# A change to a kernel

A Trainium2 kernel in raw Bass. Each change is traced through the code before it is run; then its result is given, and at the end why.

## The inputs

From the reference program:

~~~python
kernel_name = 'mk_seq_preln_d1_jaxref_r4_fe9ed5'
_drawn_inputs = setup_inputs
def setup_inputs(seed: int=0):
    np.random.seed(seed)
    _w = jnp.asarray
    def _L0_attn_setup():
        import jax, jax.numpy as jnp
        import numpy as np
        MODEL_DIM = 256
        NUM_HEADS = 16
        HEAD_DIM = MODEL_DIM // NUM_HEADS
        WINDOW_SIZE = 64
        BATCH = 1
        SEQ_LEN = 1024
        def local_causal_bias(seq_len, window_size, dtype):
            i = jnp.arange(seq_len)[:, None]
            j = jnp.arange(seq_len)[None, :]
            allowed = (j <= i) & (j > i - window_size)
            neg_inf = jnp.array(-jnp.inf, dtype=dtype)
            return jnp.where(allowed, jnp.array(0.0, dtype=dtype), neg_inf)
        key = jax.random.key(seed)
        k_h, k_q, k_k, k_v, k_o = jax.random.split(key, 5)
        s = 1.0 / np.sqrt(MODEL_DIM)
        hidden = jax.random.normal(k_h, (BATCH, SEQ_LEN, MODEL_DIM), dtype=jnp.float32)
        Wq = jax.random.normal(k_q, (MODEL_DIM, MODEL_DIM), dtype=jnp.float32) * s
        Wk = jax.random.normal(k_k, (MODEL_DIM, MODEL_DIM), dtype=jnp.float32) * s
        Wv = jax.random.normal(k_v, (MODEL_DIM, MODEL_DIM), dtype=jnp.float32) * s
        Wo = jax.random.normal(k_o, (MODEL_DIM, MODEL_DIM), dtype=jnp.float32) * s
        return {'hidden': hidden, 'Wq': Wq, 'Wk': Wk, 'Wv': Wv, 'Wo': Wo}
    _L0_attn_in = _L0_attn_setup()
    def _L0_ffn_setup():
        import jax, jax.numpy as jnp
        import numpy as np
        EPS = 1e-05
        def _quantize(W):
            gamma = jnp.mean(jnp.abs(W))
            return jnp.clip(jnp.round(W / (gamma + EPS)), -1.0, 1.0)
        key = jax.random.key(seed)
        k_x, k_w1, k_b1, k_w2, k_b2 = jax.random.split(key, 5)
        n_embd = 256
        d_ff = 4 * n_embd
        B, S = (4, 1024)
        bound1 = 1.0 / np.sqrt(n_embd)
        bound2 = 1.0 / np.sqrt(d_ff)
        x = jax.random.normal(k_x, (B, S, n_embd), dtype=jnp.float32)
        W1 = jax.random.uniform(k_w1, (d_ff, n_embd), jnp.float32, -bound1, bound1)
        b1 = jax.random.uniform(k_b1, (d_ff,), jnp.float32, -bound1, bound1)
        W2 = jax.random.uniform(k_w2, (n_embd, d_ff), jnp.float32, -bound2, bound2)
        b2 = jax.random.uniform(k_b2, (n_embd,), jnp.float32, -bound2, bound2)
        return {'x': x, 'W1': W1, 'b1': b1, 'W2': W2, 'b2': b2}
    _L0_ffn_in = _L0_ffn_setup()
    _d = {'L0_attn_hidden': _L0_attn_in['hidden'], 'L0_attn_Wq': _L0_attn_in['Wq'], 'L0_attn_Wk': _L0_attn_in['Wk'], 'L0_attn_Wv': _L0_attn_in['Wv'], 'L0_attn_Wo': _L0_attn_in['Wo'], 'L0_ffn_W1': _L0_ffn_in['W1'], 'L0_ffn_b1': _L0_ffn_in['b1'], 'L0_ffn_W2': _L0_ffn_in['W2'], 'L0_ffn_b2': _L0_ffn_in['b2']}
    _x0 = _d['L0_attn_hidden']
    _d['L0_attn_hidden'] = jax.random.normal(jax.random.fold_in(jax.random.key(seed), 1), (4, 2048, 256), dtype=_x0.dtype)
    del _x0
    return _d
def setup_inputs(seed=0):
    import zlib
    import numpy as np
    out = dict(_drawn_inputs(seed))
    spreads = {}
    factors = {'L0_ffn_b1': 22.137, 'L0_ffn_b2': 64.0}
    for name, (base, spread) in spreads.items():
        noise = np.random.default_rng([zlib.crc32(name.encode()), seed]).standard_normal(out[name].shape)
        drawn = base * np.exp(spread * noise) if base else spread * noise
        out[name] = jnp.asarray(drawn.astype(out[name].dtype))
    for name, factor in factors.items():
        out[name] = (out[name] * factor).astype(out[name].dtype)
    return out
~~~

## The kernel

This version passes the check below. Parts that the changes do not touch are left out, as marked.

~~~python
import concourse.bass as bass
from concourse import mybir
from contextlib import ExitStack
TOK, D, F = 8192, 256, 1024
CH = 512
NCH = TOK // CH
PER_BATCH = 2048 // CH
NQ = NCH * 16
NEG = -1e30
BIG = 61440.0
NX = 6
PARTS = ((0, 0), (1, 0), (0, 1))
WS = 256.0
# ... lines 14 to 31 stand in the diff
    c += first
    return c if r == 0 and 0 <= c < NCH else None
def stage_a(n, pos):
    return chunk_at(n, pos, 1)
def norm_at(n, pos, front):
    c = stage_a(n, pos)
    return 1 + front.index(n) if n in front else c if c == 0 or c and c > len(front) else None
# ... lines 39 to 54 left out
def _turns():
# ... lines 56 to 61 left out
    for i, p in enumerate((A_T[0], A_T[1], A_Q[0], A_K[0], A_V[0], A_V[1], A_Q[1], A_K[1])):
        pos["A", i] = p
    order = [(V_LATE if (stage, c, name) == ("A", 1, 4) else 16 * (c + (1 if stage == "C" else -1)) + p, stage == "A", i, stage, c, name)
             for c in range(NCH) for i, ((stage, name), p) in enumerate(pos.items())]
    turn, holder, nxt = {}, {}, 0
# ... lines 67 to 74 stand in the diff
    split = [key for key in names if key[1][0] in "tf"]
    return turn, {key: i for i, key in enumerate(names)}, {key: i for i, key in enumerate(split)}
TURN, USE, SPLIT = _turns()
def build(nc, x_d, wq_d, wk_d, wv_d, wo_d, w1_d, b1_d, w2_d, b2_d, identf_d, maskf_d, smask_d, kmask_d, out_d):
    f32, f16, b16 = mybir.dt.float32, mybir.dt.float16, mybir.dt.bfloat16
    ALU, ACT, AX = mybir.AluOpType, mybir.ActivationFunctionType, mybir.AxisListType
    x_t = x_d.rearrange("b s d -> (b s) d").rearrange("(c t p) d -> c p t d", p=128, t=4)
    out_t = out_d.rearrange("b s d -> (b s) d").rearrange("(c t p) d -> c p t d", p=128, t=4)
    with ExitStack() as ctx:
        def sb(name, shape, dt):
            return ctx.enter_context(nc.sbuf_tensor(name, shape, dt))
        def sem(name):
            return ctx.enter_context(nc.semaphore(name))
        identf = sb("identf", [128, 128], f32)
# ... lines 89 to 92 left out
        ones = sb("ones", [128, 256], f16)
# ... lines 94 to 97 left out
        fold = [sb(f"fold{i}", [128, 128], f16) for i in range(4)]
        identh = sb("identh", [128, 128], f16)
        bp = sb("bp", [128, F + D], f16)
        xs = [sb(f"x{i}", [128, 4, D], f32) for i in range(NX)]
        xnA = sb("xnA", [128, 4, D], f32)
        xnC = sb("xnC", [128, 2, D], f32)
# ... lines 104 to 113 left out
        shiftA = [sb(f"shiftA{i}", [128, 4], f32) for i in range(2)]
        shiftC = [sb(f"shiftC{i}", [128, 2], f32) for i in range(2)]
        rstdA = [sb(f"rstdA{i}", [128, 4], f32) for i in range(2)]
        rstdC = [sb(f"rstdC{i}", [128, 2], f32) for i in range(2)]
        qst = [sb(f"qs{t}", [128, 2, CH], f16) for t in range(2)]
        kst = [[sb(f"kst{b}{t}", [128, 2, 64 + CH], f16) for t in range(2)] for b in range(2)]
        qbd = [sb(f"qbd{t}", [128, 2, 4, 128, 4], f16) for t in range(2)]
        qm = sb("qm", [128, 2, 4, 128, 4], f16)
        ks = [sb(f"k{g}", [128, 1 + g // 2, 64 + CH], f16) for g in range(4)]
        kw = [sb(f"kw{g}", [128, 16, 96], f16) for g in range(2)]
# ... lines 124 to 132 left out
        th = [sb(f"th{i}", [128, 1600], f16) for i in range(2)]
        tl = [sb(f"tl{i}", [128, 1600], f16) for i in range(2)]
        osum = sb("osum", [128, 2, CH], f32)
        ohalf = sb("ohalf", [64, CH], f32)
        oT = [sb(f"oT{p}", [128, 2, CH], f16) for p in "hl"]
        hT = [sb(f"hT{p}", [128, 8, CH // 2], f16) for p in "hl"]
        gpart = sb("gpart", [128, 2, 2], f32)
# ... lines 140 to 143 left out
        banks = [ctx.enter_context(nc.psum_tensor(f"ps{i}", [128, 512], f32)) for i in range(8)]
        sbank, pvbank, cbank = banks[0:3], banks[3], banks[6:8]
        d_x = [sem(f"d_x{i}") for i in range(NX)]
# ... lines 147 to 152 stand in the diff
        d_p, d_r = ([sem(f"{n}{t}") for t in range(2)] for n in ("d_p", "d_r"))
        s_sc, s_pv, s_a, s_c = sem("s_sc"), sem("s_pv"), sem("s_a"), sem("s_c")
        s_wp, s_tp, s_gt, s_fp = sem("s_wp"), sem("s_tp"), sem("s_gt"), sem("s_fp")
        s_mx, s_rd, s_rt, s_on, s_tr = sem("s_mx"), sem("s_rd"), sem("s_rt"), sem("s_on"), sem("s_tr")
        s_alo, s_cdv, s_osum = sem("s_alo"), sem("s_cdv"), sem("s_osum")
        s_stA, s_agA, s_mvA, s_xnA = sem("s_stA"), sem("s_agA"), sem("s_mvA"), sem("s_xnA")
        s_stC, s_agC, s_mvC, s_xnC = sem("s_stC"), sem("s_agC"), sem("s_mvC"), sem("s_xnC")
        s_const, s_wlo, s_fc = sem("s_const"), sem("s_wlo"), sem("s_fc")
        s_xn0 = sem("s_xn0")
        s_gs, s_thr, s_tb, s_td = sem("s_gs"), sem("s_thr"), sem("s_tb"), sem("s_td")
        s_fe = sem("s_fe")
        s_ex, s_ahi, s_chi = sem("s_ex"), sem("s_ahi"), sem("s_chi")
        s_oc, s_whi, s_abs, s_mask = sem("s_oc"), sem("s_whi"), sem("s_abs"), sem("s_mask")
        s_lo, s_powA, s_rsA, s_powC, s_rsC = (
            sem("s_lo"), sem("s_powA"), sem("s_rsA"), sem("s_powC"), sem("s_rsC"))
        s_car, s_oh, s_ol, s_hp = sem("s_car"), sem("s_oh"), sem("s_ol"), sem("s_hp")
        d_s, d_km, s_zk, s_zm, s_kw = sem("d_s"), sem("d_km"), sem("s_zk"), sem("s_zm"), sem("s_kw")
# ... lines 170 to 176 stand in the diff
        below = hT[1][:, 4:8, :].rearrange("p a b -> p (a b)").bitcast(f32)
        def by_four(bank):
            return bank[:, :].rearrange("p (b q) -> p q b", b=4)
        def a_bank(c, w):
            return banks[TURN["A", c, w - 8 * c][0]]
        def c_bank(c, name):
            return banks[TURN["C", c, name][0]]
        def place_k(e, c, t, groups=(0, 1)):
            e.wait_ge(s_alo, 8 * c + 4 + 4 * t)
            if c >= 1:
                e.wait_ge(s_car, 2 * (c - 1) + t + 1)
            else:
                e.wait_ge(s_zk, 1)
                e.wait_ge(s_kw, 2)
            for g in (2 * t + i for i in groups):
                if c >= 1:
                    e.wait_ge(s_sc, 16 * (c - 1) + 4 * g + 4)
                w, src = 64 + CH, kst[c % 2][t][:, :, :].tensor
                row = 64 * (g % 2) * 2 * w
                if t:
                    e.dma_start(ks[g][:, :, :].rearrange("p m n -> p (m n)"),
                                bass.AP(tensor=src, offset=row, ap=[[2 * w, 64], [0, 2], [1, 2 * w]])).then_inc(d_k[g], 16)
                else:
                    e.dma_start(ks[g][:, 0, :], bass.AP(tensor=src, offset=row, ap=[[2 * w, 64], [0, 2], [1, w]])
# ... lines 201 to 221 stand in the diff
        def _(e):
            def place_v(c, m):
                b = c % 3
                e.wait_ge(s_alo, 8 * c + 6)
# ... lines 226 to 232 left out
            e.dma_start(xs[0][:, 0:2, :], x_t[0][:, 0:2, :]).then_inc(d_x[0], 16)
            e.dma_start(identf[:, :], identf_d).then_inc(d_id, 16)
            e.dma_start(kmask, kmask_d).then_inc(d_km, 16)
            e.dma_start(smask, smask_d).then_inc(d_s, 16)
            for t in range(2):
                e.dma_start(nat["q"][:, t, :], wq_d[128 * t:128 * t + 128].rearrange("(g r) d -> r g d", g=2)
                            ).then_inc(d_w["q"], 16)
            for n, d in (("k", wk_d), ("v", wv_d)):
                e.dma_start(nat[n], d.rearrange("(t p) d -> p t d", p=128)).then_inc(d_w[n], 16)
            e.dma_start(pr[1][:, :], maskf_d).then_inc(d_m, 16)
            e.wait_ge(s_bz, 1)
            for r in (0, 32):
                e.dma_start(bt[0][r:r + 1, :], b1_d.rearrange("(a n) -> a n", a=1)).then_inc(d_b, 16)
                e.dma_start(bt[1][r:r + 1, :], b2_d.rearrange("(a n) -> a n", a=1)).then_inc(d_b, 16)
            e.dma_start(n1, w1_d.rearrange("(t p) d -> p t d", p=128)).then_inc(d_w["1"], 16)
            e.dma_start(n2, w2_d.rearrange("(t p) f -> p t f", p=128)).then_inc(d_w["2"], 16)
# ... lines 249 to 256 stand in the diff
                c = spread(n, V_DMA, 17)
                if c is not None:
# ... lines 259 to 261 left out
        def _(e):
            def clear_keys_and_queries():
                e.memset(bt[0][:, :], 0.0)
                e.memset(bt[1][:, :], 0.0).then_inc(s_bz, 1)
# ... lines 266 to 268 left out
                for t in range(2):
                    ins = e.memset(qbd[t][:, :, :, :, :].rearrange("p g a j b -> p (g a j b)").bitcast(f32), 0.0)
                ins.then_inc(s_zq, 1)
            def mask_queries():
# ... lines 273 to 278 stand in the diff
                    if c >= 2:
                        for g in (2 * t, 2 * t + 1):
                            e.wait_ge(d_k[g], 16 * NKD[g // 2] * (c - 1))
                    e.tensor_copy(kst[c % 2][t][:, :, 0:64], kst[1 - c % 2][t][:, :, CH:]).then_inc(s_car, 1)
            def clear_values(b, m):
                ins = e.memset(vb[b][:, m].rearrange("p a b c d e -> p (a b c d e)").bitcast(f32), 0.0)
                if m == 3:
                    ins.then_inc(s_zv, 1)
            def biases():
# ... lines 288 to 293 stand in the diff
                if c >= 2:
                    e.wait_ge(s_xnA, 2 * c - 2)
                e.tensor_tensor(rstdA[m][:, :], veA[:, :], mhalf[:, :], ALU.pow).then_inc(s_powA, 1)
                e.wait_ge(s_powA, c + 1)
                e.tensor_tensor(shiftA[m][:, :], meanA[:, :], rstdA[m][:, :], ALU.mult).then_inc(s_rsA, 1)
            def rstd_c(h):
# ... lines 300 to 305 left out
                e.tensor_tensor(shiftC[m][:, :], meanC[:, :], rstdC[m][:, :], ALU.mult).then_inc(s_rsC, 1)
            def o_norm(c, t):
                e.wait_ge(d_r[t], 16 * (c + 1))
                e.wait_ge(s_osum, 4 * c + 2 * t + 2)
                e.tensor_tensor(osum[:, t, :], osum[:, t, :], rwide[t][:, :], ALU.mult).then_inc(s_on, 1)
            def o_split(c, t):
                e.wait_ge(s_on, 2 * c + t + 1)
                if c >= 1:
                    e.wait_ge(s_c, USE[c - 1, "wo1"] + 1)
# ... lines 315 to 320 stand in the diff
                if h >= 1:
                    e.wait_ge(s_c, USE[(h - 1) // 2, f"t{(h - 1) % 2}"] + 1)
                for t in range(2):
                    ins = e.tensor_scalar(xnC[:, t, 0:D - 1], xs[c % NX][:, 2 * u + t, 0:D - 1], rstdC[u][:, t:t + 1],
                                          shiftC[u][:, t:t + 1], ALU.mult, ALU.add)
                ins.then_inc(s_xnC, 1)
            def low(n):
# ... lines 328 to 334 left out
                e.tensor_tensor(tl[g % 2][:, o], pt[n % 3][:, :], th[g % 2][:, o], ALU.subtract).then_inc(s_lo, 1)
            for n in SLOTS:
                if n == SLOTS[0]:
                    clear_keys_and_queries()
# ... lines 339 to 351 stand in the diff
                        rstd_c(2 * c + h)
                        c_norm(c, h)
# ... lines 354 to 366 stand in the diff
                if ct is not None:
                    o_norm(*ct)
# ... lines 369 to 372 left out
        def _(e):
# ... lines 374 to 378 left out
            def widen_r(c, t):
# ... lines 380 to 382 left out
                e.dma_start(rwide[t][:, :], bass.AP(tensor=parked[t].tensor, offset=0, ap=[[1024, 8], [0, 16], [1, 512]])
                            ).then_inc(d_r[t], 16)
            def store(c, u):
                e.wait_ge(s_cdv, USE[c, f"y{u}"] + 1)
# ... lines 387 to 396 stand in the diff
                e.wait_ge(d_m, 16)
                e.activation(maskf[:, :], pr[1][:, :], ACT.Copy).then_inc(s_mask, 1)
            def weights(ws):
                for w in ws:
                    n, t = "qkvo"[w // 2], w % 2
                    e.wait_ge(s_wp, w + 1)
                    hi, src = wT[n][0][:, t, :], banks[4 + w % 4][:, 0:256]
                    if n == "v":
                        hi, src = hi.rearrange("p (a g) -> p g a", g=4), src.rearrange("p (g a) -> p g a", g=4)
# ... lines 406 to 416 stand in the diff
                e.wait_ge(s_fp, j + 1)
                e.activation(dst, cbank[0][:, :], ACT.Copy).then_inc(s_fe, 1)
            def exps(n):
# ... lines 420 to 426 left out
                for u in range(4):
                    ins = e.activation(p[:, 96 * u:96 * u + 96], bank[:, 96 * u:96 * u + 96], ACT.Exp,
                                       bias=m[:, u:u + 1], accum_out=r[:, u:u + 1])
                ins.then_inc(s_ex, 1)
            def a_norm(c, u):
# ... lines 432 to 438 stand in the diff
            def a_t(c, k):
                w = 8 * c + k
                e.wait_ge(s_a, w + 1)
                e.activation(xTA[0][:, k, :], a_bank(c, w)[:, :], ACT.Copy).then_inc(s_ahi, 1)
# ... lines 443 to 450 stand in the diff
                e.wait_ge(s_a, w + 1)
                if c >= 2:
# ... lines 453 to 455 left out
                e.activation(kst[c % 2][t][:, 0, 64:], a_bank(c, w)[:, :], ACT.Copy, scale=1 / WS).then_inc(s_ahi, 1)
            def a_v(c, u):
                w = 8 * c + 4 + u
                e.wait_ge(s_a, w + 1)
                if c >= 1:
                    e.wait_ge(d_v[(c - 1) % 3], 256 * ((c - 1) // 3 + 1))
                e.activation(vd[:, 2 * u:2 * u + 2, 0].rearrange("p t h d g -> p t (h d g)"),
                             a_bank(c, w)[:, :].rearrange("p (a b) -> p a b", b=256), ACT.Copy, scale=1 / WS).then_inc(s_ahi, 1)
            def o_copy(gg):
                e.wait_ge(s_pv, gg + 1)
                e.activation(ohalf[:, :], pvbank[0:64, :], ACT.Copy).then_inc(s_oc, 1)
            def c_t(c, h):
                e.wait_ge(s_c, USE[c, f"t{h}"] + 1)
                e.activation(xTC[0][:, :, :].rearrange("p a b -> p (a b)"), c_bank(c, f"t{h}")[:, :],
                             ACT.Copy).then_inc(s_chi, 1)
            def c_f(c, h, f):
                e.wait_ge(s_c, USE[c, f"f{h}{f}"] + 1)
                e.activation(hT[0][:, 2 * f:2 * f + 2, :].rearrange("p a b -> p (a b)"), c_bank(c, f"f{h}{f}")[:, :],
                             ACT.Relu).then_inc(s_chi, 1)
            for n in SLOTS:
                if n == SLOTS[0]:
# ... lines 477 to 497 stand in the diff
                        fold_w1(j)
                c = stage_c(n, X_DMA)
                if c is not None and c + NX < NCH:
                    e.wait_ge(d_out[c % 2], 32 * (c // 2 + 1))
                    load_x(c + NX)
# ... lines 503 to 535 left out
                        a_v(c, t)
                if 0 <= n - L_EXP < NQ:
# ... lines 538 to 544 stand in the diff
        @block.vector
        def _(e):
            def consts():
                e.memset(mhalf[:, :], -0.5).then_inc(s_const, 1)
                e.memset(mvA[:, :, 2:3], 1e-5)
                e.memset(onesf[:, :], 1.0)
                e.memset(ones[:, :], 1.0).then_inc(s_const, 1)
# ... lines 552 to 569 stand in the diff
                    hi, lo, src = wT[n][0][:, t, :], wT[n][1][:, t, :], bank[:, 0:256]
                    if n == "v":
                        hi, lo = (z.rearrange("p (a g) -> p g a", g=4) for z in (hi, lo))
                        src = src.rearrange("p (g a) -> p g a", g=4)
# ... lines 574 to 585 stand in the diff
                e.tensor_scalar(thr[:, :], cbank[0][:, 0:2], 1.0 / (D * F), 1e-5, ALU.mult, ALU.add).then_inc(s_thr, 1)
                e.wait_ge(s_thr, 1)
                e.tensor_scalar(nthr[:, :], thr[:, :], -0.5, None, ALU.mult).then_inc(s_thr, 1)
                e.wait_ge(s_thr, 2)
                e.tensor_scalar(thr[:, :], thr[:, :], 0.5, None, ALU.mult).then_inc(s_thr, 1)
                e.wait_ge(s_thr, 3)
            def ternary(j):
# ... lines 593 to 598 left out
                if j:
                    e.wait_ge(s_td, j)
                e.tensor_scalar(below[:, :], bank[:, :], nthr[:, k:k + 1], None, ALU.is_lt).then_inc(s_tb, 1)
                e.wait_ge(s_tb, j + 1)
                e.scalar_tensor_tensor(out=dst, in0=bank[:, :], scalar=thr[:, k:k + 1], in1=below[:, :],
                                       op0=ALU.is_gt, op1=ALU.subtract).then_inc(s_td, 1)
            def biggest(n):
                e.wait_ge(s_sc, n + 1)
                if n >= 4:
                    e.wait_ge(s_ex, n - 3)
                e.tensor_reduce(negm[n % 4][:, :], sbank[n % 3][:, 0:384].rearrange("p (a b) -> p a b", b=96),
                                AX.X, ALU.max, negate=True).then_inc(s_mx, 1)
# ... lines 611 to 618 left out
            def turn(n):
                e.wait_ge(s_ex, n + 1)
                if n >= 3:
# ... lines 622 to 629 stand in the diff
            def a_stats(c, u):
                e.wait_ge(d_x[c % NX], 16 * (c // NX + 1))
                if c == 0 and u:
                    e.wait_ge(d_xb, 16)
                for t in (2 * u, 2 * u + 1):
                    e.bn_stats(stA[:, t, :], xs[c % NX][:, t, :]).then_inc(s_stA, 1)
            def a_aggr(c):
                e.wait_ge(s_stA, 4 * c + 4)
                if c >= 1:
                    e.wait_ge(s_rsA, c)
# ... lines 640 to 644 left out
                e.tensor_reduce(veA[:, :], mvA[:, :, 1:3], AX.X, ALU.add).then_inc(s_mvA, 1)
            def a_t(c, k):
                w = 8 * c + k
                e.wait_ge(s_ahi, w + 1)
                e.tensor_tensor(xTA[1][:, k, :], a_bank(c, w)[:, :], xTA[0][:, k, :],
                                ALU.subtract).then_inc(s_alo, 1)
            def a_q(c, t):
                w = 8 * c + 2 + 4 * t
                e.wait_ge(s_ahi, w + 1)
                hi, lo = (qst[t][:, v, :].rearrange("p (q b) -> p q b", b=4) for v in range(2))
                e.scalar_tensor_tensor(out=lo, in0=by_four(a_bank(c, w)), scalar=1 / WS, in1=hi,
                                       op0=ALU.mult, op1=ALU.subtract).then_inc(s_alo, 1)
            def a_k(c, t):
                w = 8 * c + 3 + 4 * t
                hi, lo = (kst[c % 2][t][:, v, 64:] for v in range(2))
                e.wait_ge(s_ahi, w + 1)
                e.scalar_tensor_tensor(out=lo, in0=a_bank(c, w)[:, :], scalar=1 / WS, in1=hi,
                                       op0=ALU.mult, op1=ALU.subtract).then_inc(s_alo, 1)
            def a_v(c, u):
                w = 8 * c + 4 + u
                hi, lo = (vd[:, 2 * u:2 * u + 2, v].rearrange("p t h d g -> p t (h d g)") for v in range(2))
                e.wait_ge(s_ahi, w + 1)
                e.scalar_tensor_tensor(out=lo, in0=a_bank(c, w)[:, :].rearrange("p (a b) -> p a b", b=256),
                                       scalar=1 / WS, in1=hi, op0=ALU.mult, op1=ALU.subtract).then_inc(s_alo, 1)
            def o_add(gg):
# ... lines 670 to 673 left out
                e.tensor_tensor(osum[64 * (g % 2):64 * (g % 2) + 64, g // 2, :], pvbank[64:128, :], ohalf[:, :],
                                ALU.add).then_inc(s_osum, 1)
            def residual(c, u, name):
                x2 = xs[c % NX][:, 2 * u:2 * u + 2, :].rearrange("p a b -> p (a b)")
                e.wait_ge(s_c, USE[c, name] + 1)
                e.scalar_tensor_tensor(out=x2, in0=c_bank(c, name)[:, :], scalar=1 / WS if name[0] == "w" else 1.0,
                                       in1=x2, op0=ALU.mult, op1=ALU.add).then_inc(s_cdv, 1)
            def c_stats(c, u):
                h = 2 * c + u
                e.wait_ge(s_cdv, USE[c, f"wo{u}"] + 1)
                for t in range(2):
                    e.bn_stats(stC[:, t, :], xs[c % NX][:, 2 * u + t, :]).then_inc(s_stC, 1)
# ... lines 686 to 692 left out
                e.tensor_reduce(meanC[:, :], mvC[:, :, 0:1], AX.X, ALU.max, negate=True)
                e.tensor_reduce(veC[:, :], mvC[:, :, 1:3], AX.X, ALU.add).then_inc(s_mvC, 1)
            def c_t(c, h):
                e.wait_ge(s_chi, SPLIT[c, f"t{h}"] + 1)
                e.tensor_tensor(xTC[1][:, :, :].rearrange("p a b -> p (a b)"), c_bank(c, f"t{h}")[:, :],
                                xTC[0][:, :, :].rearrange("p a b -> p (a b)"),
                                ALU.subtract).then_inc(s_cdv, 1)
            def c_f(c, h, f):
                hi, lo = (hT[p][:, 2 * f:2 * f + 2, :].rearrange("p a b -> p (a b)") for p in range(2))
                e.wait_ge(s_chi, SPLIT[c, f"f{h}{f}"] + 1)
                e.scalar_tensor_tensor(out=lo, in0=c_bank(c, f"f{h}{f}")[:, :], scalar=0.0, in1=hi,
                                       op0=ALU.max, op1=ALU.subtract).then_inc(s_cdv, 1)
            for n in SLOTS:
# ... lines 706 to 717 stand in the diff
                    thresholds()
                if n - 1 in W_TERNARY:
                    ternary(W_TERNARY.index(n - 1))
# ... lines 721 to 771 left out
        def _(e):
            def weights(ws):
                for w in ws:
                    n, t, bank = "qkvo"[w // 2], w % 2, banks[4 + w % 4]
                    e.wait_ge(d_w[n], 32 if n == "q" else 16)
                    if w >= 4:
                        e.wait_ge(s_wlo, w - 3)
                    for c in range(2):
                        ins = e.transpose(bank[:, c * 128:(c + 1) * 128], nat[n][:, c, t * 128:(t + 1) * 128],
                                          identf[:, :])
                    ins.then_inc(s_wp, 1)
# ... lines 783 to 785 left out
            def ternary(j):
                bank = cbank[(j + 1) % 2 if j < 4 else 1]
                if j == 0:
                    e.wait_ge(d_w["1"], 16)
                    e.wait_ge(d_w["2"], 16)
                if j == 1:
                    e.wait_ge(s_thr, 1)
                if j >= 2:
                    e.wait_ge(s_td, j - 1 if j < 4 else j)
# ... lines 795 to 802 left out
            def fold_w1(j):
                bank, cols = cbank[0], slice(512 * (j % 2), 512 * (j % 2) + 512)
                if j == 0:
                    e.wait_ge(s_fc, 2)
                    e.wait_ge(s_bias, 1)
                if j == 0:
                    e.wait_ge(s_td, 4)
                else:
                    e.wait_ge(s_fe, j)
                if j < 2:
                    e.matmul(bank[:, :], identh[:, :], w1T[:, 0, cols], start=True, stop=False)
                    ins = e.matmul(bank[:, :], fold[0][:, :], w1T[:, 1, cols], start=False, stop=True)
                else:
                    e.matmul(bank[:, :], fold[1][:, :], w1T[:, 1, cols], start=True, stop=False)
                    ins = e.matmul(bank[:, :], fold[2 if j >= 4 else 3][:, :], bp[:, cols], start=False, stop=True)
                ins.then_inc(s_fp, 1)
            def scores(n):
# ... lines 820 to 822 left out
                if n >= 3:
                    e.wait_ge(s_ex, n - 2)
# ... lines 825 to 831 stand in the diff
                elif g >= 2:
                    ends = bank[:, 0:384].rearrange("p (u j k) -> p u j k", j=3, k=32)[:, :, 0:3:2, :]
                    seen = maskf[:, 288:384].rearrange("p (j k) -> p j k", k=32)[:, 0:3:2, :]
                    e.matmul(ends, identb[:, :], seen.unsqueeze(1).to_broadcast([128, 4, 2, 32]), start=True, stop=False,
                             skip_group_check=True)
                for u in range(4):
                    blk = 4 * iq + u
                    for m in range(2):
                        to = qm if g < 2 and m else qbd[g // 2]
                        keys = kw[g][:, blk, :] if g < 2 and m else ks[g][:, m, 32 * blk:32 * blk + 96]
                        ins = e.matmul(bank[:, 96 * u:96 * u + 96], to[:, g % 2, blk % 4, :, blk // 4], keys,
                                       start=(g < 2 and not first and m == 0 and u == 0),
                                       stop=(m == 1 and u == 3), skip_group_check=True)
                ins.then_inc(s_sc, 1)
            def values(gg):
# ... lines 847 to 851 left out
                else:
                    e.wait_ge(s_alo, 6)
# ... lines 854 to 863 left out
            def free(stage, c, name):
                bank, held = TURN[stage, c, name]
                if held is None and bank < 4:
                    return banks[bank]
                if held is None and bank < 6:
                    e.wait_ge(s_wlo, 6)
                elif held is None:
                    e.wait_ge(s_fe, 6)
                    e.wait_ge(s_td, 8)
                elif held[0] == "A":
                    e.wait_ge(s_alo, 8 * held[1] + held[2] + 1)
                else:
                    e.wait_ge(s_cdv, USE[held[1:]] + 1)
                return banks[bank]
            def a_t(c, k):
                bank = free("A", c, k)
# ... lines 880 to 887 stand in the diff
                bank = free("A", c, (2, 6)[t] + "qk".index(n))
                e.wait_ge(s_ahi, 8 * c + 2)
                m = 0
                for wp, xp in PARTS:
                    if xp:
                        e.wait_ge(s_alo, 8 * c + 2)
                    for k in range(2):
                        ins = e.matmul(bank[:, :], wT[n][wp][:, k, 128 * t:128 * t + 128], xTA[xp][:, k, :],
                                       start=(m == 0), stop=(m == 5))
                        m += 1
                ins.then_inc(s_a, 1)
            def a_v(c, u):
                bank = free("A", c, 4 + u)
                for t in range(2):
                    m = 0
                    for wp, xp in PARTS:
                        for k in range(2):
                            ins = e.matmul(bank[:, t * 256:(t + 1) * 256],
                                           xTA[xp][:, k, (2 * u + t) * 128:(2 * u + t + 1) * 128],
                                           wT["v"][wp][:, k, :], start=(m == 0), stop=(m == 5))
                            m += 1
                ins.then_inc(s_a, 1)
            def wo(c, u):
                bank = free("C", c, f"wo{u}")
                e.wait_ge(s_td, 8)
                e.wait_ge(s_ol, 2 * c + 2)
                for t in range(2):
                    m = 0
                    for wp, xp in PARTS:
# ... lines 917 to 930 left out
            def c_f(c, h, f):
# ... lines 932 to 935 left out
                for j in range(2):
                    ff, o = slice((2 * f + j) * 128, (2 * f + j + 1) * 128), slice(j * 256, j * 256 + 256)
                    for xp in range(2):
                        if xp:
                            e.wait_ge(s_cdv, USE[c, f"t{h}"] + 1)
                        for k in range(2):
                            w = w1L[:, ff] if xp and k else w1T[:, k, ff]
                            ins = e.matmul(bank[:, o], w, xTC[xp][:, k, :], start=(xp + k == 0),
                                           stop=(xp + k == 2))
                ins.then_inc(s_c, 1)
            def c_y(c, h, t):
                bank = free("C", c, f"y{h}")
                o = slice(t * 256, (t + 1) * 256)
                e.matmul(bank[:, o], ones[:, 0:128], bp[:, F:], start=True, stop=False)
                for hp, done, count in ((0, s_chi, SPLIT), (1, s_cdv, USE)):
                    for f in range(8):
                        if f % 2 == 0:
                            e.wait_ge(done, count[c, f"f{h}{f // 2}"] + 1)
                        ins = e.matmul(bank[:, o], hT[hp][:, f, t * 128:(t + 1) * 128], w2T[:, f, :],
                                       start=False, stop=(f == 7 and hp == 1))
                if t:
# ... lines 957 to 973 stand in the diff
                if n in W_TERNARY:
                    ternary(W_TERNARY.index(n))
                for j in range(6):
                    if n == W_FOLD[j]:
# ... lines 978 to 1013 left out
def _constants():
# ... lines 1015 to 1021 left out
    smask, kmask = np.zeros((128, 128), np.float16), np.zeros((128, 96), np.float16)
# ... lines 1023 to 1043 left out
~~~

## The check

Each version is built for the chip and then run in the instruction-level simulator with its race detector on. The run must end, and the outputs must be finite and agree with the reference within bounds. A version can fail by a data race, a semaphore race, a deadlock, NaN or inf, wrong values, a read of memory that it has not written, or a refusal by the build. The simulator fills memory that was never written with NaN and refuses most reads of bytes that still belong to an earlier tile.

## Change 1, to the kernel above

~~~diff
--- before.py
+++ after.py
@@ -14,18 +14,19 @@
 V_LATE = 10
 A_T, A_Q, A_K, A_V = (1, 2), (5, 14), (6, 15), (10, 13)
 A_STATS, A_RSTD, A_NORM = (-24, -14), -12, (-7, -6)
-N_STATS, N_RSTD, N_NORM = ((-14, 1, 11), (-13, 2, 17)), (-12, 3, 21), ((-5, 7, 23), (-3, 9, 22))
+N_STATS, N_RSTD, N_NORM = ((-20, 1, 11), (-8, 2, 17)), (-7, 3, 21), ((-7, 7, 23), (-6, 9, 22))
 Q_DMA, K_DMA, V_DMA, A_CARRY = (7, 20), (15, 22), 17, 1
 C_WO, C_STATS, C_RSTD = (8, 11), (10, 14), (12, 16)
 C_T, C_F, C_Y = (12, 17), (14, 20), (18, 25)
 OUT_DMA, X_DMA = (23, 29), 36
-X_LATE = (8, 17, 25)
+X_LATE = (2, 8, 17, 25)
 PV_LAG, O_ADD, O_SPLIT = 8, 9, 15
 R_INV, R_PARK, R_WIDEN, R_MUL = 9, 10, 11, 13
 L_MAX, L_EXP, L_TURN, L_PART = 0, 1, 2, 3
 NP = 3
-V_CLEAR = (15, 18, 22, 26)
-W_ABS, W_TERNARY, W_FOLD = (1, 2, 3, 4), (6, 8, 10, 12, 14, 16, 18, 20), (15, 16, 17, 18, 19, 20)
+W_WO = (-9, -4)
+V_CLEAR = (5, 7, 9, 11, 15, 18, 22, 26)
+W_ABS, W_TERNARY, W_FOLD = (-7, -7, 1, 3), (6, 8, 10, 12, 14, 16, 18, 20), (15, 16, 17, 18, 19, 20)
 SLOTS = range(-44, NQ + 48)
 def chunk_at(n, pos, first):
     c, r = divmod(n - pos, 16)
@@ -67,8 +68,8 @@
     for slot, _, _, stage, c, name in sorted(order):
         nxt = nxt + 1 if slot >= W_FOLD[5] + 2 else (nxt + 1) % 2
         bank = 4 + nxt % 4
-        if stage == "A" and c == 0 and 2 <= name < 6:
-            bank = name - 2
+        if stage == "A" and c == 0 and name < 6:
+            bank = name - 2 if name >= 2 else name + 2
         turn[stage, c, name] = bank, holder.get(bank)
         holder[bank] = stage, c, name
     names = [key[1:] for key in turn if key[0] == "C"]
@@ -147,6 +148,7 @@
         d_xb, d_id, d_m, d_b = sem("d_xb"), sem("d_id"), sem("d_m"), sem("d_b")
         d_w = {n: sem(f"d_w{n}") for n in "qkvo12"}
         d_q = [sem(f"d_q{t}") for t in range(2)]
+        d_qf = [sem(f"d_qf{g}") for g in range(2)]
         d_k = [sem(f"d_k{g}") for g in range(4)]
         d_v = [sem(f"d_v{b}") for b in range(3)]
         d_out = [sem(f"d_out{i}") for i in range(2)]
@@ -170,7 +172,7 @@
         s_bz, s_bh, s_bias, s_zq, s_zv = sem("s_bz"), sem("s_bh"), sem("s_bias"), sem("s_zq"), sem("s_zv")
         nat = {n: xs[2 + i // 2][:, 2 * (i % 2):2 * (i % 2) + 2, :] for i, n in enumerate("qkvo")}
         n1, n2 = (vb[2][:, 2 * i:2 * i + 2].rearrange("p m a b c d e -> p (m a b c d e)").bitcast(f32) for i in range(2))
-        junk = [hT[i // 2][:, 4 * (i % 2):4 * (i % 2) + 4, :].rearrange("p a b -> p (a b)") for i in range(4)]
+        junk = [osum[:, i, :].bitcast(f16) for i in range(2)]
         n1, n2 = n1.rearrange("p (a b) -> p a b", b=256), n2.rearrange("p (a b) -> p a b", b=1024)
         smask, kmask = pr[0][:, 0:256].bitcast(f16), pr[0][:, 256:304].bitcast(f16)
         bt = (hT[0][:, :, :].rearrange("p a b -> p (a b)").bitcast(f32), hT[1][:, 0:2, :].rearrange("p a b -> p (a b)").bitcast(f32))
@@ -201,21 +203,33 @@
                                 ).then_inc(d_k[g], 16)
                     e.dma_start(bass.AP(tensor=kw[g][:, :, :].tensor, offset=0, ap=[[2 * 1536, 64], [1, 1536]]),
                                 bass.AP(tensor=src, offset=row + w, ap=[[2 * w, 64], [32, 16], [1, 96]])).then_inc(d_k[g], 16)
-        def place_q(e, c, t, heads=((0, 1, 2, 3), (0, 1, 2, 3), (0, 1, 2, 3))):
-            if c >= 1:
-                e.wait_ge(s_sc, 16 * (c - 1) + 8 * t + 8)
-            else:
-                e.wait_ge(s_zq, 1)
-            for (to, v), hs in zip(((qbd[t], 0), (qm, 0), (qbd[t], 1)), heads):
+        def place_q(e, c, t):
+            e.wait_ge(s_sc, 16 * (c - 1) + 8 * t + 8)
+            for to, v in ((qbd[t], 0), (qm, 0), (qbd[t], 1)):
                 if to is qm and t == 1:
                     continue
-                if to is qm and c == 0:
-                    e.wait_ge(s_zm, 1)
                 e.wait_ge((s_ahi, s_alo)[v], 8 * c + 3 + 4 * t)
-                for h in hs:
+                for h in range(4):
                     e.dma_start(bass.AP(tensor=to[:, :, :, :, :].tensor, offset=(32 * h + v) * 4096 + 128 * h,
                                         ap=[[2 * 4096, 16], [512, 8], [1, 128]]),
                                 qst[t][32 * h:32 * h + 32, v, :]).then_inc(d_q[t], 16)
+        def place_first_q(e, g, to, v):
+            e.wait_ge(s_zq, 1)
+            if to is qm:
+                e.wait_ge(s_zm, 1)
+            e.wait_ge((s_ahi, s_alo)[v], 3)
+            for h in range(4):
+                e.dma_start(bass.AP(tensor=to[:, :, :, :, :].tensor, offset=(32 * h + v) * 4096 + 128 * h + 2048 * g,
+                                    ap=[[2 * 4096, 16], [512, 4], [1, 128]]),
+                            qst[0][32 * h + g:32 * h + 32:2, v, :]).then_inc(d_qf[g], 16)
+        def place_upper_q(e):
+            e.wait_ge(s_zq, 1)
+            for v in range(2):
+                e.wait_ge((s_ahi, s_alo)[v], 7)
+                for h in range(4):
+                    e.dma_start(bass.AP(tensor=qbd[1][:, :, :, :, :].tensor, offset=(32 * h + v) * 4096 + 128 * h,
+                                        ap=[[2 * 4096, 16], [512, 8], [1, 128]]),
+                                qst[1][32 * h:32 * h + 32, v, :]).then_inc(d_q[1], 16)
         NQD, NKD = (12, 8), (2, 1)
         block = ctx.enter_context(nc.Block())
         @block.sync
@@ -249,8 +263,16 @@
             for n in SLOTS:
                 for t in range(2):
                     c = spread(n, Q_DMA[t], A_Q[t] + 2)
-                    if c is not None:
-                        place_q(e, c, t, ((0, 1, 2, 3), (0, 1, 2, 3), (0, 1, 2, 3) if c or t else (2, 3)))
+                    if c:
+                        place_q(e, c, t)
+                    elif c == 0 and t:
+                        place_upper_q(e)
+                    elif c == 0:
+                        place_first_q(e, 0, qbd[0], 0)
+                        place_first_q(e, 0, qm, 0)
+                        place_first_q(e, 1, qbd[0], 0)
+                        place_first_q(e, 1, qm, 0)
+                        place_first_q(e, 1, qbd[0], 1)
                     c = spread(n, K_DMA[t], A_K[t] + 2)
                     if c is not None:
                         place_k(e, c, t, (0, 1) if c or t else (1,))
@@ -273,6 +295,10 @@
                 e.wait_ge(d_s, 16)
                 e.tensor_copy(qm[:, :, :, :, :].rearrange("p g a j b -> p (g a) (j b)").bitcast(f32),
                               pr[0][:, 0:256].unsqueeze(1).to_broadcast([128, 8, 256])).then_inc(s_zm, 1)
+            def mask_keys():
+                e.wait_ge(d_km, 16)
+                for g in range(2):
+                    e.tensor_copy(kw[g][:, :, :], kmask.unsqueeze(1).to_broadcast([128, 16, 96])).then_inc(s_kw, 1)
             def carry(c):
                 for t in range(2):
                     e.wait_ge(s_alo, 8 * (c - 1) + 4 + 4 * t)
@@ -288,6 +314,22 @@
                 e.wait_ge(d_b, 64)
                 e.tensor_copy(bp[:, 0:F], bt[0][:, :])
                 e.tensor_copy(bp[:, F:], bt[1][:, :]).then_inc(s_bh, 1)
+            def fold_consts():
+                e.wait_ge(d_id, 16)
+                last = identf[:, 127:128].to_broadcast([128, 128])
+                e.tensor_scalar(fold[0][:, :], last, -1.0, None, ALU.mult)
+                e.tensor_tensor(fold[1][:, :], identf[:, :], last, ALU.subtract)
+                e.tensor_copy(identh[:, :], identf[:, :])
+                e.memset(fold[2][:, :], 0.0)
+                e.memset(fold[3][:, :], 0.0)
+                e.memset(xnC[:, :, D - 1:D], 1.0 + 2.0 ** -12).then_inc(s_fc, 1)
+                e.wait_ge(s_fc, 1)
+                e.memset(fold[2][0:1, 127:128], 1.0)
+                e.memset(fold[3][32:33, 127:128], 4096.0).then_inc(s_fc, 1)
+            def bias_low():
+                e.wait_ge(s_bh, 1)
+                e.tensor_tensor(bp[32:64, 0:F], bt[0][32:64, :], bp[32:64, 0:F], ALU.subtract)
+                e.tensor_tensor(bp[32:64, F:], bt[1][32:64, :], bp[32:64, F:], ALU.subtract).then_inc(s_bias, 1)
             def rstd_a(c):
                 m = c % 2
                 e.wait_ge(s_mvA, c + 1)
@@ -315,6 +357,11 @@
                 e.tensor_copy(oT[0][:, t, :], osum[:, t, :]).then_inc(s_oh, 1)
                 e.wait_ge(s_oh, 2 * c + t + 1)
                 e.tensor_tensor(oT[1][:, t, :], osum[:, t, :], oT[0][:, t, :], ALU.subtract).then_inc(s_ol, 1)
+            def second_norm(u):
+                for t in (2 * u, 2 * u + 1):
+                    ins = e.tensor_scalar(xnA[:, t, :], xs[1][:, t, :], rstdA[1][:, t:t + 1], shiftA[1][:, t:t + 1],
+                                          ALU.mult, ALU.add)
+                ins.then_inc(s_xnA, 1)
             def c_norm(c, u):
                 h = 2 * c + u
                 e.wait_ge(s_rsC, h + 1)
@@ -339,13 +386,15 @@
                     e.wait_ge(s_const, 1)
                 if n == -16:
                     e.wait_ge(s_xnA, 2)
+                    e.wait_ge(s_xn0, 1)
                     mask_queries()
+                    mask_keys()
                     for m in range(4):
                         clear_values(0, m)
+                if n == 0:
                     biases()
-                if n == -9:
-                    for m in range(4):
-                        clear_values(1, m)
+                    fold_consts()
+                    bias_low()
                 for h in range(2):
                     c = stage_c(n, C_RSTD[h])
                     if c is not None:
@@ -354,13 +403,19 @@
                 c = norm_at(n, A_RSTD, N_RSTD)
                 if c is not None:
                     rstd_a(c)
+                if c == 1:
+                    e.wait_ge(s_rsA, 2)
+                    e.wait_ge(s_a, 2)
+                    second_norm(0)
+                    second_norm(1)
                 c = stage_a(n, A_CARRY)
                 if c is not None and c >= 1:
                     carry(c)
                 if n in V_CLEAR:
-                    m = V_CLEAR.index(n)
-                    e.wait_ge(s_td, 4 if m < 2 else 8)
-                    clear_values(2, m)
+                    b, m = divmod(V_CLEAR.index(n) + 4, 4)
+                    if b == 2:
+                        e.wait_ge(s_td, 4 if m < 2 else 8)
+                    clear_values(b, m)
                 if 0 <= n - L_PART < NQ:
                     low(n - L_PART)
                 ct = pair_at(n, R_MUL)
@@ -387,10 +442,6 @@
                 e.dma_start(out_t[c][:, 2 * u:2 * u + 2, :], xs[c % NX][:, 2 * u:2 * u + 2, :]).then_inc(d_out[c % 2], 16)
             def load_x(c):
                 e.dma_start(xs[c % NX][:, :, :], x_t[c]).then_inc(d_x[c % NX], 16)
-            def mask_keys():
-                e.wait_ge(d_km, 16)
-                for g in range(2):
-                    e.activation(kw[g][:, :, :], kmask.unsqueeze(1).to_broadcast([128, 16, 96]), ACT.Copy).then_inc(s_kw, 1)
             def masks():
                 e.wait_ge(d_id, 16)
                 e.activation(identb[:, :], identf[:, :], ACT.Copy)
@@ -406,11 +457,9 @@
                     e.activation(hi, src, ACT.Copy,
                                  scale=WS * (0.25 if n == "q" else 1.0)).then_inc(s_whi, 1)
             def magnitudes(j):
-                e.wait_ge(d_w["1" if j < 2 else "2"], 16)
-                if j == 0:
-                    e.wait_ge(s_bias, 1)
-                w = (n1 if j < 2 else n2).rearrange("p a b -> p (a b)")[:, 1024 * (j % 2):1024 * (j % 2) + 1024]
-                e.activation(junk[j], w, ACT.Abs, accum_out=gpart[:, j // 2, j % 2:j % 2 + 1]).then_inc(s_abs, 1)
+                e.wait_ge(d_w["2"], 16)
+                w = n2.rearrange("p a b -> p (a b)")[:, 1024 * (j % 2):1024 * (j % 2) + 1024]
+                e.activation(junk[j % 2], w, ACT.Abs, accum_out=gpart[:, 1, j % 2:j % 2 + 1]).then_inc(s_abs, 1)
             def fold_w1(j):
                 cols = slice(512 * (j % 2), 512 * (j % 2) + 512)
                 dst = (w1T[:, 0, cols], w1L[:, cols], w1T[:, 1, cols])[j // 2]
@@ -432,7 +481,7 @@
                 e.wait_ge(s_rsA, c + 1)
                 if c >= 1:
                     e.wait_ge(s_a, 8 * (c - 1) + 2)
-                for t in (2 * u, 2 * u + 1):
+                for t in (2 * u, 2 * u + 1) if c else (0,):
                     ins = e.activation(xnA[:, t, :], xs[c % NX][:, t, :], ACT.Identity,
                                        bias=shiftA[c % 2][:, t:t + 1], scale=rstdA[c % 2][:, t:t + 1])
                 ins.then_inc(s_xnA, 1 if c else 2)
@@ -443,8 +492,11 @@
             def a_q(c, t):
                 w = 8 * c + 2 + 4 * t
                 e.wait_ge(s_a, w + 1)
-                if c >= 1:
-                    e.wait_ge(d_q[t], 16 * NQD[t] * c)
+                if c == 1 and t == 0:
+                    for g in range(2):
+                        e.wait_ge(d_qf[g], 16 * 12)
+                elif c >= 1:
+                    e.wait_ge(d_q[t], 16 * NQD[t] * (c - 1 + t))
                 e.activation(qst[t][:, 0, :].rearrange("p (q b) -> p q b", b=4), by_four(a_bank(c, w)), ACT.Copy, scale=1 / WS).then_inc(s_ahi, 1)
             def a_k(c, t):
                 w = 8 * c + 3 + 4 * t
@@ -477,21 +529,21 @@
                     e.dma_start(xs[0][:, 2:4, :], x_t[0][:, 2:4, :]).then_inc(d_xb, 16)
                     load_x(1)
                     e.dma_start(nat["o"], wo_d.rearrange("(t p) d -> p t d", p=128)).then_inc(d_w["o"], 16)
-                    mask_keys()
                 if n == -16:
-                    weights(range(6))
-                    e.wait_ge(s_wlo, 4)
-                    load_x(2)
+                    weights(range(2))
+                if n == -12:
+                    weights(range(2, 6))
                     masks()
-                if n == -12:
+                if n == W_WO[1]:
                     weights(range(6, 8))
                 if n == A_K[0] + 2 - 16:
-                    place_q(e, 0, 0, ((), (), (0, 1)))
+                    place_first_q(e, 0, qbd[0], 1)
                     place_k(e, 0, 0, (0,))
                 if n in X_LATE:
-                    e.wait_ge(s_wlo, 8)
-                    load_x(3 + X_LATE.index(n))
-                if n in W_ABS:
+                    j = X_LATE.index(n)
+                    e.wait_ge(s_wlo, 8 if j else 4)
+                    load_x(2 + j)
+                if n in W_ABS[2:]:
                     magnitudes(W_ABS.index(n))
                 for j in range(6):
                     if n - 1 == W_FOLD[j]:
@@ -538,7 +590,7 @@
                     exps(n - L_EXP)
                 for u in range(2):
                     c = norm_at(n, A_NORM[u], N_NORM[u])
-                    if c is not None and (c, u) != (0, 1):
+                    if c is not None and (c, u) != (0, 1) and c != 1:
                         a_norm(c, u)
             e.wait_ge(d_out[0], 32 * NCH // 2)
             e.wait_ge(d_out[1], 32 * NCH // 2)
@@ -552,18 +604,6 @@
                 e.memset(mvC[:, :, 2:3], 1e-5)
                 for t in range(2):
                     e.memset(rden[t][:, :, 16:32], 0.0)
-            def fold_consts():
-                e.wait_ge(d_id, 16)
-                last = identf[:, 127:128].to_broadcast([128, 128])
-                e.tensor_scalar(fold[0][:, :], last, -1.0, None, ALU.mult)
-                e.tensor_tensor(fold[1][:, :], identf[:, :], last, ALU.subtract)
-                e.tensor_copy(identh[:, :], identf[:, :])
-                e.memset(fold[2][:, :], 0.0)
-                e.memset(fold[3][:, :], 0.0)
-                e.memset(xnC[:, :, D - 1:D], 1.0 + 2.0 ** -12).then_inc(s_fc, 1)
-                e.wait_ge(s_fc, 1)
-                e.memset(fold[2][0:1, 127:128], 1.0)
-                e.memset(fold[3][32:33, 127:128], 4096.0).then_inc(s_fc, 1)
             def weights(ws):
                 for w in ws:
                     n, t, bank = "qkvo"[w // 2], w % 2, banks[4 + w % 4]
@@ -574,12 +614,12 @@
                     e.wait_ge(s_whi, w + 1)
                     e.scalar_tensor_tensor(out=lo, in0=src, scalar=WS * (0.25 if n == "q" else 1.0), in1=hi,
                                            op0=ALU.mult, op1=ALU.subtract).then_inc(s_wlo, 1)
-            def bias_low():
-                e.wait_ge(s_bh, 1)
-                e.tensor_tensor(bp[32:64, 0:F], bt[0][32:64, :], bp[32:64, 0:F], ALU.subtract)
-                e.tensor_tensor(bp[32:64, F:], bt[1][32:64, :], bp[32:64, F:], ALU.subtract).then_inc(s_bias, 1)
+            def magnitudes():
+                e.wait_ge(d_w["1"], 16)
+                e.tensor_reduce(gpart[:, 0, :], n1.rearrange("p (k a) b -> p k (a b)", k=2), AX.X, ALU.add,
+                                apply_absolute_value=True)
             def sums():
-                e.wait_ge(s_abs, 4)
+                e.wait_ge(s_abs, 2)
                 e.tensor_reduce(gsum[:, :], gpart[:, :, :], AX.X, ALU.add).then_inc(s_gs, 1)
             def thresholds():
                 e.wait_ge(s_gt, 1)
@@ -622,8 +662,8 @@
                     e.wait_ge(s_lo, n - 2)
                 e.transpose(pt[n % 3][:, :], pr[n % NP][:, :]).then_inc(s_tr, 1)
             def first_norm():
-                e.wait_ge(s_rsA, 1)
-                for t in range(2, 4):
+                e.wait_ge(s_powA, 1)
+                for t in range(1, 4):
                     ins = e.tensor_scalar(xnA[:, t, :], xs[0][:, t, :], meanA[:, t:t + 1], rstdA[0][:, t:t + 1],
                                           ALU.add, ALU.mult)
                 ins.then_inc(s_xn0, 1)
@@ -706,12 +746,13 @@
                 if n == SLOTS[0]:
                     consts()
                 if n == -16:
-                    weights(range(6))
+                    weights(range(2))
                 if n == -12:
+                    weights(range(2, 6))
+                if n == W_WO[1]:
                     weights(range(6, 8))
-                if n == -8:
-                    fold_consts()
-                    bias_low()
+                if n == W_ABS[0]:
+                    magnitudes()
                 if n == W_TERNARY[0] - 2:
                     sums()
                 if n == W_TERNARY[0]:
@@ -825,7 +866,10 @@
                 else:
                     e.wait_ge(s_mask, 1)
                     e.wait_ge(s_alo, n + 3)
-                e.wait_ge(d_q[g // 2], 16 * NQD[g // 2] * (c + 1))
+                if c == 0 and g < 2:
+                    e.wait_ge(d_qf[g], 16 * 12)
+                else:
+                    e.wait_ge(d_q[g // 2], 16 * NQD[g // 2] * (c + g // 2))
                 e.wait_ge(d_k[g], 16 * NKD[g // 2] * (c + 1))
                 if first:
                     e.matmul(bank[:, 0:384], identb[:, :], maskf[:, :], start=True, stop=False, skip_group_check=True)
@@ -880,8 +924,8 @@
                 for t in range(4):
                     if t % 2 == 0:
                         e.wait_ge(s_xnA, 2 * c + 1 + t // 2)
-                        if c == 0 and t == 2:
-                            e.wait_ge(s_xn0, 1)
+                    if c == 0 and t == 1:
+                        e.wait_ge(s_xn0, 1)
                     ins = e.transpose(bank[:, 128 * t:128 * t + 128], xnA[:, t, k * 128:(k + 1) * 128], identf[:, :])
                 ins.then_inc(s_a, 1)
             def a_qk(c, t, n):
@@ -957,17 +1001,19 @@
                     ins.then_inc(s_c, 1)
             def idle(count):
                 for _ in range(count):
-                    e.matmul(banks[3][:, 0:256], ones[:, 0:128], ones[:, :], start=True, stop=True)
+                    e.matmul(banks[1][:, 0:256], ones[:, 0:128], ones[:, :], start=True, stop=True)
             e.wait_ge(s_const, 2)
             idle(28)
             e.wait_ge(d_id, 16)
             for n in SLOTS:
                 if n == -16:
-                    weights(range(4))
-                    idle(8)
+                    weights(range(2))
+                if n == -13:
+                    weights(range(2, 4))
+                    idle(3)
                     weights(range(4, 6))
                     idle(6)
-                if n == -13:
+                if n == W_WO[0]:
                     weights(range(6, 8))
                 if n == W_TERNARY[0] - 1:
                     mean()
~~~

### Trace

1. The diff, hunk by hunk.
 - Constants: chunk 1 to 3 statistics move, `X_LATE` gains slot 2, `W_WO` is new, `V_CLEAR` has eight slots and `W_ABS` changes.
 - `_turns`: A-stage names 0 and 1 of chunk 0 go to banks 2 and 3.
 - `d_qf` is new, with `place_first_q` and `place_upper_q`; `place_q` serves c >= 1 only.
 - `junk` moves from `hT` to `osum`.
 - GpSimd takes `mask_keys`, `fold_consts`, `bias_low` and `second_norm`.
 - ScalarE: half of `magnitudes` leaves, `a_norm` of chunk 0 does tile 0 only, and `a_q` waits change.
 - VectorE: `magnitudes` of W1 arrives, and `first_norm` does tiles 1 to 3.
 - Weight transposes and their evacuations are split over slots.
 - TensorE: `scores` and `a_t` waits change, and `idle` moves to bank 1.

2. Query layout. The old DMA took 32 source partitions of 512 into `[16][8][128]`. Element i*1024 + ga*128 + x comes from partition 2i + ga//4, so parity is g. The new source `32 * h + g:32 * h + 32:2` has 16 partitions, and the destination adds `2048 * g` with 4 blocks of 512. Both sides have 8192 elements and the same mapping, so the layout holds.

3. Query counts. For g=0, sync issues `qbd[0]` hi and `qm`, and ScalarE issues `qbd[0]` lo: 3*4 = 12 DMAs. For g=1, sync issues all three: 12. Waits are on `16 * 12`, the full total, so the two issuing queues cannot satisfy the wait early. For t=0, `d_q[0]` starts at c=1; `scores` waits 192*c, and `a_q` waits 192*(c-1) for c >= 2. For t=1, chunk 0 adds 8 DMAs, and the waits are 128*(c+1) and 128*c. At c=1, t=0 `a_q` waits on both `d_qf`. All counts agree through c=15.

4. First norm. ScalarE writes tile 0 and increments `s_xnA` by 2; VectorE writes tiles 1 to 3 and increments `s_xn0`. TensorE waits `s_xnA` >= 1 before tile 0, `s_xn0` before tile 1 and `s_xnA` >= 2 before tile 2. `meanA` is the negated mean if the ADD is to be right; the formula (x + meanA)*rstd is the old one. `s_powA` >= 1 covers `rstdA[0]`. This closes on the waits.

5. Second norm. GpSimd waits `s_rsA` >= 2, its own completion, and `s_a` >= 2, so both chunk 0 transposes have read `xnA`. `xs[1]` reached it through the statistics chain to `s_mvA`. It raises `s_xnA` from 2 to 4, and `a_t(1)` wants 3 and 4. Can its increments mix with ScalarE's? Chunk 0's +2 was awaited at slot -16, and chunk 2's `a_norm` waits `s_a` >= 10, after `a_t(1)`. The increments are ordered. `rstd_a(2)` overwrites `rstdA[0]` after GpSimd awaited `s_xn0`.

6. Moved constants. `mask_keys` writes `kw` before `s_kw` reaches 2, which `place_k` awaits at c=0. `fold_consts` awaits `s_fc` before the second memsets, and GpSimd touches SBUF only. `bias_low` awaits `s_bh`; TensorE awaits `s_fc` 2 and `s_bias`. The bias rows in `hT` are no longer overwritten by `junk`, so dropping that wait loses nothing. `V_CLEAR` gives b=1 for 5, 7, 9, 11 and b=2 for the rest, the latter behind `s_td`.

7. Magnitudes. `W_ABS[2:]` is (1, 3), with indices 2 and 3, so `junk[0]` and `junk[1]` and both `gpart[:, 1, ...]` columns are written. An `osum` row is 512 f32, exactly 1024 f16. VectorE reduces `n1` as [128, 2, 1024] into two columns. `s_abs` reaches 2, as `sums` waits. The VectorE reduce carries no increment and the Trainium skill warns that a same-engine read after write is not safe alone. Between slots -7 and 4 VectorE awaits later VectorE increments, such as `s_stA` in `a_aggr(2)`, so the earlier reduce is complete. `o_add` writes `osum` far later.

8. `load_x(2)` at slot 2 while `N_STATS` puts chunk 2's first statistics at slot 1: a deadlock? VectorE stalls at slot 1 on `d_x[2]`. ScalarE reaches slot 2's top after `exps(0)`, which needs `biggest(0)`, VectorE slot 0. Nothing printed for ScalarE before the load needs VectorE beyond that. It stalls but ends. `s_wlo` >= 4 covers `nat["q"]` and `nat["k"]`, which share `xs[2]`.

9. Banks. A0 names 0 to 5 use banks 2, 3, 0, 1, 2, 3. Name 4 waits `s_alo` >= 1 and name 5 `s_alo` >= 2. `scores(0..2)` wait `s_alo` 3, 4, 5, and `values` waits 6. The `idle` matmuls on bank 1 at slot -13 precede `a_k` at -10 on the same engine. Weights 4 and 5 in banks 4 and 5 wait `s_wlo` 1 and 2; weights 6 and 7 wait 3 and 4. A0 names 6 and 7 still meet `s_wlo` 6 in `free`.

10. A lost wait: before, `a_t(0)` sat in bank 4 or 5 and `free` made TensorE wait `s_wlo` >= 6. Now banks 2 and 3 return without it. Who orders `wT` before `a_qk` and `a_v` of chunk 0? For q, the transpose of weight 5 waited `s_wlo` >= 2. For k (slot -10) and v (slots -6 and -3), no direct wait is printed. Indirectly, `a_q` awaits `s_alo` >= 2 before `a_k` is issued. If VectorE's `a_t(0, 1)` is issued after `weights(range(2, 6))`, which leads slot -12, that count implies all six low halves and, through `s_whi`, the high ones.

11. Which side is it on? ScalarE's `place_k(e, 0, 0, (0,))` at slot -8 needs `s_alo` 4, so ScalarE evacuates `a_k` at most one slot after TensorE. VectorE's slot for `a_t` is in omitted lines. One slot after TensorE is -13, ahead of the weights, and would race. Two slots after is -12, behind them, and is ordered. `A_T` at 2 and `A_Q[0]` at 5 leave room for ScalarE at 3 and VectorE at 4, which fits the second reading without proving it.

12. Deadlock in the split weights: TensorE finishes both `a_t(0)` before slot -13's transposes, ScalarE and VectorE take those at -12, and the waits for weights 4 and 5 need only weights 0 and 1. There is no cycle.

13. Weighing. Counts, layouts, norms, masks and bank turns close on printed waits. The riskiest access is the k and v weight read in `a_qk` and `a_v`. The line that would close it is `e.wait_ge(s_alo, 8 * c + 2)` together with VectorE program order, whose deciding slot is omitted; if that slot is early, the first failure is a data race on `wT`. No printed line proves a fault, so the forecast is a narrow pass.

Verdict before the run: it passes the check (chance of passing: 57 in 100).

### Result

The version failed with a data race.

~~~text
RaceCondition: Single-core race (core 0)
READ(wkh) without proper synchronization with prior op WRITE(wkh) which is Activation instruction #9, but this READ is only synchronized with Activation instructions through #8.
Prior Instruction I-3247 : ACT Activation wait:S[s_wp]>=3 out=[dt.float16@wkh_set:[[512, 128], [1, 256]]] in=[dt.float32@ps6_set:[[512, 128], [1, 256]], 0, 256, 0] func=ActivationFunctionType.Copy  update:S[s_whi]++1
Current Instruction I-9602 :  PE Matmult wait:S[s_ahi]>=2 out=[dt.float32@ps1_set:[[512, 128], [1, 512]]] in=[dt.float16@xTAh_set:[[1024, 128], [1, 512]], dt.float16@wkh_set:[[512, 128], [1, 128]]] start_tensor_calc=True stop_tensor_calc=False tile_size=(128, 128) tile_position=(0, 0) 
~~~

## Trying a fix

Steps 10 and 11 found it, in the early reading: `wkh` in the matmul to `ps1` is chunk 0's `a_k`; `s_ahi` >= 2 reaches only Activation #8, while weight 2 is #9. Count 4 of `s_wlo` must guard k. Likewise `a_v` needs count 6.

~~~diff
--- before.py
+++ after.py
@@ -931,4 +931,6 @@
             def a_qk(c, t, n):
                 bank = free("A", c, (2, 6)[t] + "qk".index(n))
+                if c == 0 and n == "k":
+                    e.wait_ge(s_wlo, 4)
                 e.wait_ge(s_ahi, 8 * c + 2)
                 m = 0
@@ -943,4 +945,6 @@
             def a_v(c, u):
                 bank = free("A", c, 4 + u)
+                if c == 0:
+                    e.wait_ge(s_wlo, 6)
                 for t in range(2):
                     m = 0
~~~

Each `s_wlo` increment follows its `s_whi` wait on VectorE, so counts 4 and 6 cover both halves of k and v. Weight 5's wait already covers q. The transposes stand before these waits in TensorE order, and their evacuations at slot -12 need no chunk 0 key or value product, so no cycle appears. The remaining risk is a second fault hidden behind this race, such as the stall on `d_x[2]` around slots 1 and 2. Chance of passing: 82 in 100.

The patched version failed with a data race.

~~~text
RaceCondition: Serialization hazard (Pool instruction with Q7 core 0 reading SBUF partitions 32-47 then Pool instruction with Q7 core 2 reading SBUF partitions 32-47): the earlier instruction is Pool instruction #38 and engine Pool is only synchronized with Pool instructions through #34 when the current instruction issues; two Q7 cores both reading, or both writing, the same 16 SBUF partitions at the same time can corrupt data and hang the Pool engine (seen on trn2 hardware). Make the Pool engine wait for the earlier instruction's completion before it issues the current one.
Earlier instruction:
I-1221 :  PL TensorTensor out=[dt.float16@bp_set+41984:[[1280, 32], [1, 256]]] in=[dt.float32@hTl_set+32768:[[1024, 32], [1, 256]], dt.float16@bp_set+41984:[[1280, 32], [1, 256]]] op=AluOpType.subtract  update:S[s_bias]++1
Current instruction:
[cut]
~~~

### A second try, on top of the first

The run shows that the first fault is gone; a hazard that it hid now shows. The change moved `bias_low` to GpSimd, where cores count from the operand's start partition. Its operands `bp[32:64]` and `bt` start at 32, so core 0 reads 32-47. The earlier instruction, Pool #38, is the last subtract, which increments `s_bias`. The current one is cut; it reads 32-47 with core 2, as likely any following 128-partition instruction does. Pool is synchronized through #34, the `xnC` memset awaited by `s_fc` 1; the `fold[2]` and `fold[3]` row memsets and two subtracts make #35 to #38. The repair must make Pool await #38. A wait for `s_bias` ending `bias_low` guards every successor and also covers `fold[3][32:33]`; no other printed Pool operand starts off partition 0.

~~~diff
--- before.py
+++ after.py
@@ -331,4 +331,5 @@
                 e.tensor_tensor(bp[32:64, 0:F], bt[0][32:64, :], bp[32:64, 0:F], ALU.subtract)
                 e.tensor_tensor(bp[32:64, F:], bt[1][32:64, :], bp[32:64, F:], ALU.subtract).then_inc(s_bias, 1)
+                e.wait_ge(s_bias, 1)
             def rstd_a(c):
                 m = c % 2
~~~

`s_bias` has one increment, on Pool #38, so the wait holds back all later Pool instructions until it completes. Entry is already safe: `s_fc` 1 covers the full-height instructions, and the shifted ones between share core 0. Pool waits only on its own earlier work, which adds no cycle, and TensorE's wait on `s_bias` is unchanged. Another fault behind this one, in an omitted line or a later chunk, remains possible. Chance of passing: 85 in 100.

The patched version passed the check.

The runs confirm both cures: the race on `wkh` gave way to the Pool hazard, and the wait on `s_bias` removed that. The `a_v` wait was not tested alone, and the patched version was not run on a chip. All three waits order real accesses and keep the change. They order more than the two messages ask: high-half k and v products also await low halves, and GpSimd idles until `bias_low` completes. The Pool wait could instead stand before the next instruction of full height.

## Why change 1 failed

The rule comes from the code and the message: a read of `wT` needs a wait, direct or through a chain, that covers its write, by the ScalarE copy for a high half and by the VectorE subtraction for a low half. Before the change, the turn of names 0 and 1 took them through `e.wait_ge(s_wlo, 6)` in `free`, ahead of every chunk 0 product.

A Pool instruction counts its cores from its operand's start partition, so a completion wait or an explicit drain must stand between a shifted instruction and one of full height on the same partitions, whichever comes first, when both read them or both write them. Before the change `bias_low` ran on VectorE, which has no Q7 cores.

A chip can be harmed too: the Trainium skill's overview says that engines run in parallel and synchronize only through semaphores, so stale weights are possible (not run).

The trace in hindsight. Step 10 found the lost wait, and step 11 let it go: "leave room for ScalarE at 3 and VectorE at 4, which fits the second reading without proving it". Spare room between slots was taken as order, and step 13 then forecast a pass.

The message refutes the second reading. The preceding `a_q` had waited `s_alo` >= 2, so had VectorE's `a_t(0, 1)` followed its weights 2 to 5, TensorE would have been ordered past Activation #9. VectorE's `a_t(0, 1)` therefore precedes them. Step 13's "no printed line proves a fault" should have read that no printed line orders the access.

Step 6 missed the second fault. It checked the semaphores of the moved `bias_low` and that "GpSimd touches SBUF only", but not that `bp[32:64]` shifts the cores of a Pool instruction. Step 13's "No printed line proves a fault" is false for this move: the start at partition 32 is printed, and so is `carry(1)` at slot 1, a full-height Pool copy with no printed wait for the last subtract.

The counts in step 3 and the q part of step 10 hold on recount. Step 1 misread the constants without consequence: in `N_STATS`, `N_RSTD` and `N_NORM` only the first entries, those of chunk 1, change, and chunks 2 and 3 keep their slots.

To carry over. When a change moves a tile to a bank whose `free` path has no wait, or delays weight evacuations, list every operand the old bank wait ordered by accident and require for each a wait, direct or through a chain, that covers its write. When it moves work to GpSimd, check each operand's start partition too. Where two Pool instructions would put different cores on the same 16 partitions, both reading or both writing, await the earlier one before the later one issues.
